# A change to a kernel

A Trainium2 kernel in raw Bass. Each change is traced through the code before it is run; then its result is given, and at the end why.

## The inputs

From the reference program:

~~~python
kernel_name = 'mk_seq_postln_d1_jaxref_r8_7d66d2'
~~~

The reference program's inputs, by name, type and shape:

~~~text
L0_attn_x: float32 [4, 1024, 256]
L0_attn_in_proj_w: float32 [1160, 256]
L0_attn_conv_w: float32 [640, 4]
L0_attn_conv_b: float32 [640]
L0_attn_dt_bias: float32 [8]
L0_attn_A_log: float32 [8]
L0_attn_D: float32 [8]
L0_attn_ssm_norm_w: float32 [512]
L0_attn_out_proj_w: float32 [256, 512]
L0_attn_norm_mamba_w: float32 [256]
L0_attn_norm_moe_w: float32 [256]
L0_attn_gate_w: float32 [8, 256]
L0_attn_w1: float32 [8, 1024, 256]
L0_attn_w2: float32 [8, 256, 1024]
L0_attn_sp1_w: float32 [128, 256]
L0_attn_sp1_b: float32 [128]
L0_attn_sp2_w: float32 [128, 128]
L0_attn_sp2_b: float32 [128]
L0_attn_harm_w: float32 [5, 128]
L0_attn_harm_b: float32 [5]
L0_attn_unc_w: float32 [1, 128]
L0_attn_unc_b: float32 [1]
L0_attn_tox_w: float32 [1, 128]
L0_attn_tox_b: float32 [1]
L0_ffn_w_gate: int8 [256, 1024]
L0_ffn_w_up: int8 [256, 1024]
L0_ffn_w_down: int8 [1024, 256]
L0_ffn_s_gate: float32 [1024]
L0_ffn_s_up: float32 [1024]
L0_ffn_s_down: float32 [256]
~~~

## The kernel

This version passes the check below. Parts that the changes do not touch are left out, as marked.

~~~python
from contextlib import ExitStack
import concourse.bass as bass
from concourse import mybir
F32 = mybir.dt.float32
F32R = mybir.dt.float32r
I32 = mybir.dt.int32
U32 = mybir.dt.uint32
I8 = mybir.dt.int8
ALU = mybir.AluOpType
ACT = mybir.ActivationFunctionType
AX = mybir.AxisListType
P = 128
D = 256
KD = D // P
# ... lines 15 to 23 left out
TAPS = 4
# ... lines 25 to 27 left out
CH = GT // P
NG = T // GT
NE = 8
FF = 1024
KF = FF // P
ROWS = 256
RT = ROWS // P
REGION = T + ROWS
RMS_EPS = 1e-6
LN_EPS = 1e-5
A_LOG_MAX = 80.0
DECAY_MIN = -1e30
SMALL = 1.0 / 64
SOFT_LINKS = 11
ROUTE_LINKS = 14
CONV_DMAS, SMALL_DMAS = 3, 6
COUNT_LINKS = 8 + NE + 1
ITEMS, FIRST, PAD_ROW, SLOT, SKIP, NEED, END, TABLE = (
# ... lines 46 to 51 stand in the diff
    shape = list(ap.shape)
    shape[dim] = n
    return ap.to_broadcast(shape)
def flat(ap):
    return ap.rearrange("p a b -> p (a b)")
def wait(eng, sem, value):
    if value > 0:
        eng.wait_ge(sem, value)
FFN_W = 2 * KD * FF + KF * D
MAX_ITEMS = 2 * T // ROWS + NE + 2 * LAST
NQ = CH * NG
SEQ = L // P
LA_T, DECAYS, CONVS, X_INS = 2, 6, 3, 3
FUSED, X1_BUFS = 4, 3
# ... lines 66 to 76 left out
    def __call__(self, instruction, passed=None):
# ... lines 78 to 90 left out
def whole_layer(nc, io, dram, cst, routing, lasting, out):
    ctx, mamba_mem, expert_mem, ffn_mem = ExitStack(), ExitStack(), ExitStack(), ExitStack()
    with ctx:
# ... lines 94 to 96 left out
        half, zero1, zeros, table = cst["half"], cst["zero1"], cst["zeros"], routing["table"]
        moe_w = cst["moe_w"]
        rows_all, gap_all = routing["rows"], routing["gap"]
        with mamba_mem:
# ... lines 101 to 103 left out
            x_in = sb("x_in", [P, X_INS, CH, D])
# ... lines 105 to 107 left out
            x_norm = sb("x_norm", [P, CH, D])
# ... lines 109 to 114 left out
            w_out = sb("w_out", [P, KI, D])
# ... lines 116 to 142 left out
            h1_sq = sb("h1_sq", [P, D])
            tail_stat = sb("tail_stat", [P, 2, 8])
            h1 = sb("h1", [P, 2, D])
            x_res = sb("x_res", [P, 2, CH, D])
            xm = sb("xm", [P, 2, CH, D])
# ... lines 148 to 166 left out
        W1, W2 = KD * FF, KF * D
        with expert_mem:
            def sb(name, shape, dt=F32):
                return expert_mem.enter_context(nc.sbuf_tensor("e_" + name, shape, dt))
            y_rows = sb("y_rows", [P, RT, D])
# ... lines 172 to 177 left out
            x_rows = sb("x_rows", [P, RT, D])
            x_hi = sb("x_hi", [P, KD, ROWS], F32R)
            x_lo = sb("x_lo", [P, KD, ROWS], F32R)
            eh_hi = sb("h_hi", [P, KF, ROWS], F32R)
            eh_lo = sb("h_lo", [P, KF, ROWS], F32R)
# ... lines 183 to 186 left out
        with ffn_mem:
# ... lines 188 to 190 left out
            f_hi = sb("f_hi", [P, 2, KF, GT], F32R)
            f_lo = sb("f_lo", [P, 2, KF, GT], F32R)
            f_gate = sb("gate", [P, 2, GT])
            f_fused = sb("fused", [P, FUSED, GT])
            f_y = sb("y", [P, 2, CH, D])
            f_out = sb("out_t", [P, 2, CH, D])
            f_s_gu = sb("s_gu", [P, 2, KF])
            f_s_down = sb("s_down", [P, D])
            f_back = sb("back", [P, 2, CH, 2, D])
            f_res = sb("res", [P, 2, CH, D])
            f_mixed = sb("mixed", [P, 2, CH, D])
            f_bn = sb("bn", [P, 2, CH, 6])
            f_mv = sb("mv", [P, CH, 2])
            f_norm = sb("norm", [P, 3, CH])
            f_x1 = sb("x1", [P, X1_BUFS, CH, D])
            fx_hi = sb("x_hi", [P, 2, KD, GT], F32R)
            fx_lo = sb("x_lo", [P, 2, KD, GT], F32R)
            f_mv2 = sb("mv2", [P, CH, 2])
            f_norm2 = sb("norm2", [P, 3, CH])
            f_seen = sb("seen", [P, 3])
            f_bank = [ffn_mem.enter_context(nc.psum_tensor(f"f_bank{i}", [P, 512], F32)) for i in range(8)]
        wg = ffn_w[:, 0:KD * FF].rearrange("p (k f) -> p k f", k=KD)
        wu = ffn_w[:, KD * FF:2 * KD * FF].rearrange("p (k f) -> p k f", k=KD)
        wd = ffn_w[:, 2 * KD * FF:].rearrange("p (k d) -> p k d", k=KF)
        f_rows = routing["back_rows"]
        gate_ps, up_ps, fxt_ps, down_ps = f_bank[0:2], f_bank[2:4], (f_bank[7], f_bank[4]), f_bank[5:7]
        share, pairs, half_w, part_w = routing["share"], KF // 2, (W1 + W2) // 2, (W1 + W2) // SPLITS
        h_ps, ext_ps, ey_ps = e_bank[0:KF // 2], e_bank[KF // 2], e_bank[KF // 2 + 1:]
        proj_ps = bank[0:2]
        dt_ps, cum_ps, rank_ps = bank[3][:, 0:32], bank[3][:, 0:80], [bank[1][:, 0:64]] * (NG - 1) + [bank[7][:, D:D + 64]]
        inter_ps = bank[2][:, D:2 * D], bank[6][:, 0:D]
        intra_ps, x_ps, yt_ps = bank[3], bank[4], bank[6]
        cb_ps, bt_ps = bank[5][:, 0:P], bank[5][:, P:P + NS]
        xmt_ps = [bank[2][:, 0:KD * P]] * (NQ - 1) + [bank[7][:, D:D + KD * P]]
        state_ps, out_ps, logit_ps = bank[7][:, 0:DI // 2], bank[7][:, 0:D], bank[7][:, 0:NE]
        s = {n: sem(n) for n in (
            "filled", "constants_ready", "weights_in", "a_in", "conv_in", "small_in", "w_split", "w_scaled", "a_exp", "a_ready", "iota_ready", "sides_ready",
            "x_loaded0", "x_loaded1", "x_loaded2", "ss_ready", "ms_ready", "rs_ready", "xn_ready", "ht_done",
# ... lines 229 to 233 left out
            "yg_ready", "yss_ready", "yt_done", "yt_ready", "out_done", "ms2_ready", "rs2_ready", "h1_ready",
            "xres_ready", "hss_ready", "ms3_ready", "rs3_ready", "xm_ready", "xmt_done", "xmt_ready",
            "logit_done", "logit_ready", "route_link", "hot_ready", "rank_done", "rank_read", "rows_ready", "back_ready",
            "xres_stored", "xm_sent0", "xm_sent1", "counts_link", "back_filled")}
        es = {n: sem("e_" + n) for n in (
            "w_in", "w0_split", "w_split", "w_ready", "pad_filled", "x_in", "xt_done", "x_hi_ready",
            "x_lo_ready", "h_done", "h_act_ready", "h_hi_ready", "h_lo_ready", "y_done", "y_out",
            "y_stored", "pool_passed", "pe_passed", "w8_in", "share_exp", "share_link", "ffn_w_ready")}
        fs = {n: sem("f_" + n) for n in (
            "scales_in", "back_in0", "back_in1", "res_in0", "res_in1", "mixed_one", "mixed_both",
# ... lines 244 to 250 stand in the diff
                eng.wait_ge(s[f"xm_sent{par}"], 16 * 2 * CH * ((groups + 1 - par) // 2))
        def experts(eng, body):
            with eng.Fori(0, NE // 2) as pair:
                for par in range(2):
                    e = 2 * pair + par
                    items = eng.value_load(table[0:1, bass.ds(ITEMS + e, 1)], min_val=1, max_val=T // ROWS)
                    first = eng.value_load(table[0:1, bass.ds(FIRST + e, 1)], min_val=0, max_val=MAX_ITEMS + EARLY)
                    body(e, par, items, first)
        def tile_of(i):
            return (i + KC - 1) % KC
# ... lines 261 to 265 left out
        def _(sp):
# ... lines 267 to 328 left out
            def f_store(g):
                sp.wait_ge(fs["out_ready"], g + 1)
                sp.dma_start(out[g], f_out[:, g % 2]).then_inc(fs[f"out_stored{g % 2}"], 16)
# ... lines 332 to 334 left out
            sp.dma_start(f_s_down[:], io["s_down"].partition_broadcast(P)).then_inc(fs["scales_in"], 16)
# ... lines 336 to 338 left out
                    n = nc.s_assert_within(skip + g, 0, T // ROWS - 1, skip_runtime_bounds_check_because=
                                           "the items skipped are among those that the expert's rows fill")
                    rows_in(e * REGION + n * ROWS, first + g)
            experts(sp, body)
            ended = sp.value_load(table[0:1, FIRST + NE:FIRST + NE + 1], min_val=EARLY, max_val=MAX_ITEMS + EARLY)
            done = sp.value_load(table[0:1, ITEMS + NE - 1:ITEMS + NE], min_val=LAST, max_val=T // ROWS - LAST)
            for k in range(LAST):
                rows_in((NE - 1) * REGION + (done + k) * ROWS, ended + k)
            sp.wait_ge(s["c_moved0"], 16 * NG // 2)
            sp.wait_ge(s["c_moved1"], 16 * NG // 2)
# ... lines 349 to 358 stand in the diff
                i = nc.gpsimd.memset(cst[n][:], 0.0 if n == "ident" else 1.0)
            i.then_inc(s["filled"], 1)
            pool.wait_ge(s["filled"], 1)
            for n, op, mult, step in (("ident", ALU.not_equal, 1, -1), ("le", ALU.is_ge, -1, 1),
                                      ("gt", ALU.is_gt, 1, -1), ("lt", ALU.is_gt, -1, 1)):
                m = cst[n][:]
                nc.gpsimd.affine_select(out=m, in_=m, compare_op=op, fill=1.0 if n == "ident" else 0.0,
                                        base=0, pattern=[[step, P]], channel_multiplier=mult)
            nc.gpsimd.memset(zero1[:], 0.0)
            nc.gpsimd.memset(zeros[:], 0.0)
            nc.gpsimd.memset(half[:], -0.5).then_inc(s["constants_ready"], 1)
# ... lines 370 to 374 left out
            def norm(g):
                pool.wait_ge(s["ms_ready"], g + 1)
                nc.gpsimd.tensor_tensor(stat[:, 2, :], stat[:, 1, :], half[:], ALU.pow)\
                    .then_inc(s["rs_ready"], 1)
            def spread(g, c, it):
# ... lines 380 to 384 left out
                nc.gpsimd.tensor_tensor(la_t[:, n % LA_T], bcast(la[:, c, :], 2, P), bcast(le[:], 1, NH), ALU.mult)\
                    .then_inc(s["lat_ready"], 1)
            def decayed_state(q):
# ... lines 388 to 390 left out
                nc.gpsimd.tensor_tensor(state_p[:], state[:], bcast(pex[:, q // CH % 2, at:at + NH // 2], 2, HD),
                                        ALU.mult).then_inc(s["statep_ready"], 1)
            def y_norm(q):
                pool.wait_ge(s["ms2_ready"], q + 1)
                nc.gpsimd.tensor_tensor(tail_stat[:, q % 2, 2:3], tail_stat[:, q % 2, 1:2], half[:, 0:1], ALU.pow)\
                    .then_inc(s["rs2_ready"], 1)
            def h1_norm(q):
                pool.wait_ge(s["ms3_ready"], q + 1)
                nc.gpsimd.tensor_tensor(tail_stat[:, q % 2, 5:6], tail_stat[:, q % 2, 4:5], half[:, 0:1], ALU.pow)\
# ... lines 400 to 473 left out
            def f_gather(g, share_of=range(2 * CH)):
                if g >= 2:
                    pool.wait_ge(fs["mixed_both"], g - 1)
                for n in share_of:
                    at = 2 * CH * g + n
                    nc.gpsimd.indirect_dma_start(
                        out=f_back[:, g % 2, n // 2, n % 2, :], out_offset=None, in_=dram["back"],
                        in_offset=bass.IndirectOffsetOnAxis(ap=f_rows[:, at:at + 1], axis=0))\
                        .then_inc(fs[f"back_in{g % 2}"], 16)
            def f_deviation(g, tile, ready, read, done):
                pool.wait_ge(fs[ready], g + 1)
                if g:
                    pool.wait_ge(fs[read], g)
                nc.gpsimd.tensor_tensor(tile[:, 1], tile[:, 0], half[:], ALU.pow).then_inc(fs[done], 1)
            ended = pool.value_load(table[0:1, FIRST + NE:FIRST + NE + 1], min_val=EARLY,
                                    max_val=MAX_ITEMS + EARLY)
            need = [pool.value_load(table[0:1, NEED + k:NEED + k + 1], min_val=1, max_val=MAX_ITEMS + EARLY)
                    for k in range(2)]
            pool.wait_ge(s["back_ready"], 1)
# ... lines 493 to 514 stand in the diff
                out = xm[:, 1] if g == 1 else x_norm
                act.wait_ge(s[f"x_loaded{g % X_INS}"], 16 * (g // X_INS + 1))
                wait(act, s["ms_ready"], g)
                if g != 1:
                    wait(act, s["ht_done"], KD * g)
                for c in range(CH):
                    nc.scalar.activation(out[:, c], x_in[:, g % X_INS, c, :], ACT.Square,
                                         accum_out=stat[:, 0, c:c + 1]).then_inc(s["ss_ready"], 1)
            def h_parts(g):
                if g == 0:
                    act.wait_ge(s["conv_in"], 16 * CONV_DMAS)
                for k in range(KD):
                    act.wait_ge(s["ht_done"], KD * g + k + 1)
                    nc.scalar.activation(h_hi[:, k], proj_ps[1 - k][:], ACT.Copy, scale=nm_w[:, k:k + 1])\
                        .then_inc(s["h_hi_ready"], 1)
            def softplus(g):
# ... lines 531 to 534 left out
                nc.scalar.activation(soft[:, 3], soft[:, 2], ACT.Ln, bias=1.0).then_inc(s["soft_exp"], 1)
# ... lines 536 to 545 left out
            def raw_out(g, i):
                act.wait_ge(s["tile_done"], KC * g + i + 1)
                wait(act, s["conv_ready"], KC * (g - 1))
                nc.scalar.activation(raw[:, g % 2, tile_of(i), TAPS - 1:], proj_ps[tile_bank(i)][:], ACT.Identity)\
                    .then_inc(s["raw_ready"], 1)
            def tap(g, i):
# ... lines 552 to 554 left out
                nc.scalar.activation(conv[:, n % CONVS], raw[:, g % 2, k, TAPS - 1:], ACT.Identity,
                                     bias=conv_b[:, k:k + 1], scale=conv_w[:, k, TAPS - 1:]).then_inc(s["tap_ready"], 1)
# ... lines 557 to 592 left out
            def normalize(q):
# ... lines 594 to 597 left out
                nc.scalar.activation(xm[:, g % 2, c, :], h1[:, q % 2], ACT.Copy, scale=tail_stat[:, q % 2, 5:6])\
# ... lines 599 to 612 left out
            def x_parts(i):
                act.wait_ge(es["xt_done"], i + 2)
                for k in range(KD):
                    nc.scalar.activation(x_hi[:, k], ext_ps[:, k * ROWS:(k + 1) * ROWS], ACT.Copy,
                                         scale=moe_w[:, k:k + 1]).then_inc(es["x_hi_ready"], 1)
# ... lines 618 to 625 left out
            def y_store(i, at):
                act.wait_ge(es["y_stored"], 16 * (i + 1))
                act.wait_ge(es["y_done"], i + 2)
                for r in range(RT):
                    nc.scalar.activation(y_rows[:, r, :], ey_ps[r][:, 0:D], ACT.Copy).then_inc(es["y_out"], 1)
# ... lines 631 to 633 left out
            for it in range(-7, NQ):
# ... lines 635 to 701 left out
                if it == NQ - CH:
                    nc.scalar.activation(warm[:], half[:, 0:1], ACT.Silu)
# ... lines 704 to 736 left out
            def f_normalize(to, x, tile, done):
                for c in range(CH):
                    i = nc.scalar.activation(to[:, c], x[:, c], ACT.Identity, bias=tile[:, 2, c:c + 1],
                                             scale=tile[:, 1, c:c + 1])
                i.then_inc(fs[done], 1)
            def f_scale1(g):
                act.wait_ge(fs["shift_ready"], g + 1)
                if g >= X1_BUFS:
                    act.wait_ge(fs["y_ready"], g - X1_BUFS + 1)
                f_normalize(f_x1[:, g % X1_BUFS], f_mixed[:, g % 2], f_norm, "x1_ready")
            def f_scale2(g):
                act.wait_ge(fs["shift2_ready"], g + 1)
                if g >= 2:
                    act.wait_ge(fs[f"out_stored{g % 2}"], 16 * (g // 2))
                f_normalize(f_out[:, g % 2], f_y[:, g % 2], f_norm2, "out_ready")
            def fx_parts(g):
                for k in range(KD):
                    act.wait_ge(fs["xt_done"], KD * g + k + 1)
                    nc.scalar.activation(fx_hi[:, g % 2, k], fxt_ps[k][:], ACT.Copy).then_inc(fs["x_hi_ready"], 1)
            def f_part(n):
                act.wait_ge(fs["fused_ready"], n + 1)
                nc.scalar.activation(f_hi[:, n // KF % 2, n % KF], f_fused[:, n % FUSED], ACT.Copy)\
# ... lines 759 to 761 left out
            end = act.value_load(table[0:1, END:END + 1], min_val=0, max_val=MAX_ITEMS - LAST)
            act.wait_ge(fs["scales_in"], 32)
            for k in range(LAST):
# ... lines 765 to 771 left out
                else:
                    fx_parts(0)
                y_store(i, end + k)
            for n in range(NG * KF):
                g, f = divmod(n, KF)
                if n == KF:
                    act.wait_ge(es["y_stored"], 16 * (ended + LAST + 1))
                act.wait_ge(fs["gate_done"], n + 1)
                if n >= 2:
                    act.wait_ge(fs["fused_ready"], n - 1)
                nc.scalar.activation(f_gate[:, f % 2], gate_ps[f % 2][:], ACT.Silu, scale=f_s_gu[:, 0, f:f + 1])\
# ... lines 783 to 789 stand in the diff
                if f == 7 and g >= 2:
# ... lines 791 to 797 stand in the diff
            def split_mm(out, a_hi, a_lo, b_hi, b_lo, first, last):
                mm(out, a_hi, b_hi, start=first, stop=False)
                mm(out, a_hi, b_lo, start=False, stop=False)
                return mm(out, a_lo, b_hi, start=False, stop=last)
            def transposes(g):
                pe.wait_ge(s["xn_ready"], CH * (g + 1))
                for k in range(KD):
                    wait(pe, s["decay_ready"], 2 * CH * (g - 1) + 3 + k)
                    for c in range(CH):
                        i = nc.tensor.transpose(proj_ps[1 - k][:, c * P:(c + 1) * P],
                                                x_norm[:, c, k * P:(k + 1) * P], ident[:])
# ... lines 809 to 853 left out
            def sums(g):
# ... lines 855 to 858 left out
                for n, m in enumerate((le, gt)):
# ... lines 860 to 989 left out
            def down(i, par):
                w2h = ew_hi[par][:, W1:].rearrange("p (k d) -> p k d", k=KF)
                w2l = ew_lo[par][:, W1:].rearrange("p (k d) -> p k d", k=KF)
                pe.wait_ge(es["y_out"], RT * i + 1)
                order = [(r, p) for r in range(RT) for p in range(pairs - 1)] + [(r, pairs - 1) for r in range(RT)]
                for r, p in order:
                    pe.wait_ge(es["h_lo_ready"], pairs * i + p + 2)
                    for k in (2 * p, 2 * p + 1):
                        t = slice(r * P, (r + 1) * P)
                        out = ey_ps[r][:, 0:D]
                        mm(out, eh_hi[:, k, t], w2h[:, k], start=k == 0, stop=False)
                        mm(out, eh_hi[:, k, t], w2l[:, k], start=False, stop=False)
                        m = mm(out, eh_lo[:, k, t], w2h[:, k], start=False, stop=k == KF - 1)
# ... lines 1003 to 1088 left out
            def f_transposes(g):
                pe.wait_ge(fs["x1_ready"], g + 1)
                if g:
                    pe.wait_ge(fs["x_lo_ready"], KD * g)
                for k in range(KD):
                    for c in range(CH):
                        i = nc.tensor.transpose(fxt_ps[k][:, c * P:(c + 1) * P],
                                                f_x1[:, g % X1_BUFS, c, k * P:(k + 1) * P], ident[:])
                    i.then_inc(fs["xt_done"], 1)
            def f_unit(g, f):
                n = KF * g + f
                t = slice(f * P, (f + 1) * P)
                if f == 0:
                    pe.wait_ge(fs["x_lo_ready"], KD * (g + 1))
                for w_t, ps, done, freed in ((wg, gate_ps, "gate_done", "gate_ready"),
                                             (wu, up_ps, "up_done", "fused_ready")):
                    if n >= 2:
                        pe.wait_ge(fs[freed], n - 1)
                    for k in range(KD):
                        mm(ps[f % 2][:], w_t[:, k, t], fx_hi[:, g % 2, k], start=k == 0, stop=False)
                        i = mm(ps[f % 2][:], w_t[:, k, t], fx_lo[:, g % 2, k], start=False, stop=k == KD - 1)
                    i.then_inc(fs[done], 1)
            def f_down(g, f):
                c = f // 2
                o = down_ps[c // 2][:, (c % 2) * D:(c % 2 + 1) * D]
                if g and f % 4 == 0:
                    pe.wait_ge(fs["y_scaled"], 2 * (g - 1) + f // 4 + 1)
                for k in range(KF // 2 * (f % 2), KF // 2 * (f % 2 + 1)):
                    if c == 0:
                        pe.wait_ge(fs["f_lo_ready"], KF * g + k + 1)
                    t = slice(c * P, (c + 1) * P)
                    mm(o, f_hi[:, g % 2, k, t], wd[:, k], start=k == 0, stop=False)
                    i = mm(o, f_lo[:, g % 2, k, t], wd[:, k], start=False, stop=k == KF - 1)
                if f % 2:
                    i.then_inc(fs["down_done"], 1)
            ended = pe.value_load(table[0:1, FIRST + NE:FIRST + NE + 1], min_val=EARLY,
                                  max_val=MAX_ITEMS + EARLY)
            for k in range(LAST):
# ... lines 1127 to 1130 left out
                    up(1, p)
                if k < LAST - 1:
                    x_transposes(i + 1)
                else:
                    f_transposes(0)
                down(i, 1)
            for g in range(NG):
                for f in range(KF):
                    f_unit(g, f)
                    if g and f:
# ... lines 1141 to 1147 stand in the diff
        @block.vector
        def _(dve):
            tt, stt, ts = nc.vector.tensor_tensor, nc.vector.scalar_tensor_tensor, nc.vector.tensor_scalar
            dve.sem_inc(es["h_lo_ready"], 1)
            nc.vector.memset(table[:, 0:FIRST], 0)
            nc.vector.memset(table[:, FIRST:FIRST + 1], EARLY)
            nc.vector.memset(table[:, FIRST + 1:], 0)
            nc.vector.memset(raw[:, 0, :, 0:TAPS - 1], 0.0).then_inc(s["halo_ready"], 1)
            nc.vector.memset(b_tok[:], 0.0)
            nc.vector.memset(side[:, 0:NS], 0.0)
            nc.vector.memset(side[:, 2 * NS:], 0.0)
            nc.vector.memset(side[:, NS:2 * NS], 1.0).then_inc(s["sides_ready"], 1)
            def moment(g):
                dve.wait_ge(s["ss_ready"], CH * (g + 1))
                ts(stat[:, 1, :], stat[:, 0, :], 1.0 / D, RMS_EPS, ALU.mult, ALU.add)\
                    .then_inc(s["ms_ready"], 1)
            def norm(g):
                dve.wait_ge(s["rs_ready"], g + 1)
                if g == 1:
                    dve.wait_ge(s["ht_done"], KD)
                for c in range(CH):
                    ts(x_norm[:, c, :], x_in[:, g % X_INS, c, :], stat[:, 2, c:c + 1], None, ALU.mult)\
                        .then_inc(s["xn_ready"], 1)
            def h_parts(g):
                for k in range(KD):
                    dve.wait_ge(s["h_hi_ready"], KD * g + k + 1)
                    stt(h_lo[:, k], proj_ps[1 - k][:], nm_w[:, k:k + 1], h_hi[:, k].bitcast(F32),
                        ALU.mult, ALU.subtract).then_inc(s["h_lo_ready"], 1)
            def scales():
# ... lines 1177 to 1179 left out
                for k in range(KI):
                    ts(w_out[:, k, :], w_out[:, k, :], ssm_w[:, k:k + 1], None, ALU.mult)
                    ts(d_diag[:, k], ident[:], d_col[:, k:k + 1], None, ALU.mult)
                for k in range(KD):
                    i = ts(gate_w[:, k], gate_w[:, k], moe_w[:, k:k + 1], None, ALU.mult)
                i.then_inc(s["w_scaled"], 1)
            def softplus_in(g):
# ... lines 1187 to 1189 left out
                link(tt(v, dt_ps, dt_bias[:].rearrange("p c h -> p (c h)"), ALU.add))
                stt(soft[:, 1], v, -1.0, v, ALU.mult, ALU.min).then_inc(s["soft_in"], 1)
            def softplus_out(g):
# ... lines 1193 to 1196 left out
                link(ts(p, u, -0.25, 1.0 / 3, ALU.mult, ALU.add))
                link(tt(d, p, u, ALU.mult))
                link(stt(p, d, -0.5, u, ALU.add, ALU.mult))
                link(stt(d, p, 1.0, u, ALU.add, ALU.mult))
                link(tt(p, d, ln, ALU.subtract))
                link(ts(m, u, SMALL, None, ALU.is_lt))
                link(tt(d, p, m, ALU.mult))
                link(tt(p, d, ln, ALU.add))
                link(stt(dt[:, g % 2], v, 0.0, p, ALU.max, ALU.add))
                link(tt(m, dt[:, g % 2], a_neg[:].rearrange("p c h -> p (c h)"), ALU.mult))
                wait(dve, s["seg_done"], 2 * CH * g)
                ts(la[:].rearrange("p c h -> p (c h)"), m, DECAY_MIN, None, ALU.max).then_inc(s["la_ready"], 1)
                assert link.n == SOFT_LINKS - 1
            def end_weights(g):
                dve.wait_ge(s["pex_ready"], g + 1)
                wait(dve, s["xend_ready"], keeps(CH * (g - 1)))
                tt(dt_end[:, g % 2], dt[:, g % 2], pex[:, g % 2, 32:64], ALU.mult).then_inc(s["dtend_ready"], 1)
# ... lines 1214 to 1216 left out
            def convolve(g, i):
# ... lines 1218 to 1222 left out
                for m in range(TAPS - 1):
                    r = stt(acc, raw[:, g % 2, k, m:m + GT], conv_w[:, k, m:m + 1], acc, ALU.mult, ALU.add)
# ... lines 1225 to 1227 left out
            def middle(q):
                g, c = divmod(q, CH)
                if q % SEQ:
                    dve.wait_ge(s["inter_done"], 2 * inters(q + 1))
                    wait(dve, s["ytok_ready"], inters(q))
                    for n in range(2):
                        heads = slice(n * NH // 2, (n + 1) * NH // 2)
                        i = tt(y_in[:, heads], inter_ps[n].rearrange("p (h d) -> p h d", h=NH // 2),
                               bcast(pex[:, g % 2, c * NH:(c + 1) * NH][:, heads], 2, HD), ALU.mult)
# ... lines 1237 to 1239 left out
                    tt(intra_ps[:], flat(y_in[:]), intra_ps[:], ALU.add).then_inc(s["ytok_ready"], 1)
# ... lines 1241 to 1246 left out
                tt(y_gated[:, q % 2], intra_ps[:], z_act[:, g % 2, c, :], ALU.mult).then_inc(s["yg_ready"], 1)
            def hand_on(q):
                dve.wait_ge(s["state_done"], keeps(q + 1))
                wait(dve, s["inter_done"], 2 * inters(q + 1))
                if q % SEQ:
                    dve.wait_ge(s["statep_ready"], mids(q + 1))
                    tt(flat(state[:]), flat(state_p[:]), state_ps, ALU.add).then_inc(s["state_ready"], 1)
                else:
                    nc.vector.tensor_copy(flat(state[:]), state_ps).then_inc(s["state_ready"], 1)
            def front(q):
                g, c = divmod(q, CH)
                dve.wait_ge(s["s1_done"], q + 1)
                tt(cb_ps, cb_ps, le[:], ALU.mult).then_inc(s["cb_ready"], 1)
                wait(dve, s["intra_done"], q - 1)
                tt(x_dt[:, q % 2], x_ps[:].rearrange("p (h d) -> p h d", h=NH),
                   bcast(dt[:, g % 2, c * NH:(c + 1) * NH], 2, HD), ALU.mult).then_inc(s["xdt_ready"], 1)
                if q % SEQ != SEQ - 1:
                    dve.wait_ge(s["dtend_ready"], g + 1)
                    wait(dve, s["state_done"], keeps(q - 1))
                    tt(x_end[:, q % 2], x_ps[:].rearrange("p (h d) -> p h d", h=NH),
                       bcast(dt_end[:, g % 2, c * NH:(c + 1) * NH], 2, HD), ALU.mult).then_inc(s["xend_ready"], 1)
# ... lines 1268 to 1270 left out
                tt(m, m, bcast(cb_ps, 1, NH), ALU.mult).then_inc(s["m_ready"], 1)
            def y_moment(q):
                dve.wait_ge(s["yss_ready"], q + 1)
                wait(dve, s["rs2_ready"], q - 1)
                ts(tail_stat[:, q % 2, 1:2], tail_stat[:, q % 2, 0:1], 1.0 / DI, RMS_EPS, ALU.mult, ALU.add)\
                    .then_inc(s["ms2_ready"], 1)
            def residual(q):
                g, c = divmod(q, CH)
                dve.wait_ge(s["out_done"], q + 1)
                dve.wait_ge(s["rs2_ready"], q + 1)
# ... lines 1281 to 1283 left out
                stt(h1[:, q % 2], out_ps, tail_stat[:, q % 2, 2:3], x, ALU.mult, ALU.add).then_inc(s["h1_ready"], 1)
# ... lines 1285 to 1287 left out
                tt(x_res[:, g % 2, c, :], h1[:, q % 2], x, ALU.add).then_inc(s["xres_ready"], 1)
            def h1_moment(q):
                dve.wait_ge(s["hss_ready"], q + 1)
                wait(dve, s["rs3_ready"], q - 1)
                ts(tail_stat[:, q % 2, 4:5], tail_stat[:, q % 2, 3:4], 1.0 / D, RMS_EPS, ALU.mult, ALU.add)\
# ... lines 1293 to 1297 left out
            def route_a(g):
# ... lines 1299 to 1308 left out
                for k in range(2):
                    r = tt(hot[:, k], bcast(iota_e[:], 1, CH), top_f[:, :, k:k + 1].to_broadcast([P, CH, NE]),
                           ALU.is_equal)
                link(r)
                tt(hot[:, 2], hot[:, 0], hot[:, 1], ALU.add).then_inc(s["hot_ready"], 1)
                link(tt(gap_all[:, CH * g:CH * (g + 1)], top[:, :, 1], top[:, :, 0], ALU.subtract))
                return link
            def route_b(g, link):
                dve.wait_ge(s["rank_read"], g + 1)
                for c in range(CH):
                    link(tt(run[:, c + 1, :], run[:, c, :], rank_in[:, 32 + c * NE:32 + (c + 1) * NE], ALU.add))
                link(tt(rank[:], run[:, 0:CH, :], rank_in[:, 0:32].rearrange("p (c e) -> p c e", c=CH), ALU.add))
                for k in range(2):
                    r = tt(picked[:, k], rank[:], hot[:, k], ALU.mult)
                link(r)
                for k in range(2):
                    r = nc.vector.tensor_reduce(row_f[:, :, k], picked[:, k], AX.X, ALU.add)
# ... lines 1326 to 1331 left out
            def split_first(n):
                dve.wait_ge(es["w0_split"], n + 1)
                t = slice(n * part_w, (n + 1) * part_w)
                i = tt(ew_lo[0][:, t], stage[:, t], ew_hi[0][:, t].bitcast(F32), ALU.subtract)
                if n % 2:
                    i.then_inc(es["w_ready"], 1)
            def x_parts(i):
                dve.wait_ge(es["x_hi_ready"], KD * (i + 1))
                for k in range(KD):
                    stt(x_lo[:, k], ext_ps[:, k * ROWS:(k + 1) * ROWS], moe_w[:, k:k + 1], x_hi[:, k].bitcast(F32),
                        ALU.mult, ALU.subtract).then_inc(es["x_lo_ready"], 1)
            def h_low(i, p):
# ... lines 1344 to 1346 left out
                tt(flat(eh_lo[:, 2 * p:2 * p + 2]), h_ps[p][:],
                   flat(eh_hi[:, 2 * p:2 * p + 2]).bitcast(F32), ALU.subtract).then_inc(es["h_lo_ready"], 1)
            def counts():
                link = Link(dve, s["counts_link"], 1)
                row = slice(0, 1)
                end, before, n_rows, n_items = run[:, 0, :], run[:, 3, :], tally[:, 0], tally[:, 1]
                skip, late = spec[:, 3:4], run[:, 4, 0:1]
                link(nc.vector.tensor_copy(table[:, PAD_ROW:PAD_ROW + NE], end[row]))
                nc.vector.tensor_copy(n_rows[:, NE:], spec[:, 4:6])
                link(tt(n_rows[:, 0:NE], end, base_e[:], ALU.subtract))
                link(ts(n_rows, n_rows, 1.0, float(ROWS - 1), ALU.max, ALU.add))
                ts(n_rows[:, NE - 1:NE], n_rows[:, NE - 1:NE], float(2 * LAST * ROWS), None, ALU.max)
                link(stt(skip, spec[:, 1:2], spec[:, 2:3], spec[:, 0:1], ALU.mult, ALU.add))
                link(nc.vector.tensor_copy(items_i[:], n_rows))
                link(ts(items_i[:], items_i[:], ROWS.bit_length() - 1, None, ALU.arith_shift_right))
                link(nc.vector.tensor_copy(n_items, items_i[:]))
                ts(routing["step"][:], n_items[:, 0:NE], float(ROWS), float(-REGION), ALU.mult, ALU.add)
                link(stt(skip, n_items[:, 0:1], -1.0, skip, ALU.add, ALU.min))
                ts(late, skip, -1.0, float(EARLY), ALU.mult, ALU.add)
                for e in range(NE):
                    link(tt(before[:, e:e + 1], n_items[:, e:e + 1], before[:, e - 1:e] if e else zero1[:],
                            ALU.add))
# ... lines 1369 to 1372 left out
                tt(table[:, ITEMS:ITEMS + 1], n_items[row, 0:1], skip[row], ALU.subtract)
                ts(table[:, ITEMS + NE - 1:ITEMS + NE], n_items[row, NE - 1:NE], float(-LAST), None, ALU.add)
                ts(table[:, NEED:NEED + 2], n_items[row, NE:], before[row, NE - 2:NE - 1], late[row], ALU.add, ALU.add)
                ts(table[:, END:END + 1], before[row, NE - 1:NE], float(-LAST), None, ALU.add)
                ts(table[:, FIRST + NE:FIRST + NE + 1], before[row, NE - 1:NE], late[row], float(-LAST), ALU.add, ALU.add)
                link(ts(table[:, FIRST + 1:FIRST + NE], before[row, 0:NE - 1], late[row], None, ALU.add))
                assert link.n == COUNT_LINKS, link.n
            def shares():
                link = Link(dve, es["share_link"], 2 * (NE - 1))
                dve.wait_ge(es["share_exp"], 1)
                link(ts(share[:, 0], share[:, 1], 1.0, None, ALU.add))
                link(nc.vector.reciprocal(share[:, 0], share[:, 0]))
                link(tt(share[:, 1], share[:, 1], share[:, 0], ALU.mult))
            def back_rows():
                link = Link(dve, es["share_link"], 0)
                for e in range(1, NE):
                    link(ts(moved[:], rows_all[:], float(e * REGION), routing["step"][:, e - 1:e], ALU.is_ge,
                            ALU.mult))
                    link(tt(shift[:], shift[:], moved[:], ALU.add) if e > 1
                         else nc.vector.tensor_copy(shift[:], moved[:]))
                tt(routing["back_rows"][:], rows_all[:], shift[:], ALU.add).then_inc(s["back_ready"], 1)
# ... lines 1394 to 1398 left out
            ts(a_neg[:], a_log[:], A_LOG_MAX, None, ALU.min).then_inc(s["a_exp"], 1)
# ... lines 1400 to 1404 left out
            for k in range(KD):
# ... lines 1406 to 1408 left out
                tt(w_lo[:, k], w_stage[:, k], w_hi[:, k].bitcast(F32), ALU.subtract)\
                    .then_inc(s["w_split"], 1)
            dve.wait_ge(s["a_exp"], 2)
            ts(a_neg[:], a_neg[:], -1.0, None, ALU.mult).then_inc(s["a_ready"], 1)
            dve.wait_ge(s["a_ready"], 1)
            links = {}
            for it in range(-7, NQ):
# ... lines 1416 to 1457 left out
                if w == 1 and 0 <= g - 3 < NG - 2:
                    route_b(g - 3, links[g - 3])
                    if g - 3 < 2:
                        ts(spec[:, 4 + g - 3:5 + g - 3], run[:, 0, NE - 1:NE], float(-(NE - 1) * REGION), None, ALU.add)
                    if g - 3 == NG - 3:
                        ts(spec[:, 0:1], run[:, 0, 0:1], float(ROWS), None, ALU.is_ge)
                        ts(spec[:, 1:2], run[:, 0, 0:1], float(2 * ROWS), None, ALU.is_ge)
# ... lines 1465 to 1475 left out
            ts(spec[:, 2:3], run[:, 0, 0:1], float(3 * ROWS), 1.0, ALU.is_ge, ALU.add)
# ... lines 1477 to 1506 left out
            def mix_first(g):
                dve.wait_ge(fs[f"back_in{g % 2}"], 16 * 2 * CH * (g // 2 + 1))
                dve.wait_ge(fs[f"res_in{g % 2}"], 16 * (g // 2 + 1))
                if g >= 2:
                    dve.wait_ge(fs["x1_ready"], g - 1)
                for c in range(CH):
                    i = stt(f_mixed[:, g % 2, c], f_back[:, g % 2, c, 0], share[:, 0, CH * g + c:CH * g + c + 1],
                            f_res[:, g % 2, c], ALU.mult, ALU.add)
                i.then_inc(fs["mixed_one"], 1)
            def mix_second(g):
                dve.wait_ge(fs["mixed_one"], g + 1)
                for c in range(CH):
                    i = stt(f_mixed[:, g % 2, c], f_back[:, g % 2, c, 1], share[:, 1, CH * g + c:CH * g + c + 1],
                            f_mixed[:, g % 2, c], ALU.mult, ALU.add)
                i.then_inc(fs["mixed_both"], 1)
            def f_stats(g, n, x, ready, done):
                dve.wait_ge(fs[ready], g + 1)
                for c in range(CH):
                    i = nc.vector.bn_stats(f_bn[:, n, c], x[:, c])
                i.then_inc(fs[done], 1)
            def f_moments(g, n, to, tile, stated, aggregated, done):
                dve.wait_ge(fs[stated], g + 1)
                for c in range(CH):
                    i = nc.vector.bn_aggr(to[:, c], f_bn[:, n, c])
                i.then_inc(fs[aggregated], 1)
                dve.wait_ge(fs[aggregated], g + 1)
                ts(tile[:, 0], to[:, :, 1], LN_EPS, None, ALU.add).then_inc(fs[done], 1)
            def f_shift(g, to, tile, ready, done):
                dve.wait_ge(fs[ready], g + 1)
                stt(tile[:, 2], to[:, :, 0], -1.0, tile[:, 1], ALU.mult, ALU.mult).then_inc(fs[done], 1)
            def mix_moments(g):
                f_moments(g, 0, f_mv, f_norm, "mix_stats", "mix_moments", "var_ready")
            def mix_shift(g):
                f_shift(g, f_mv, f_norm, "rs_ready", "shift_ready")
            def y_moments(g):
                f_moments(g, 1, f_mv2, f_norm2, "y_stats", "y_moments", "var2_ready")
            def y_shift(g):
                f_shift(g, f_mv2, f_norm2, "rs2_ready", "shift2_ready")
            def scale_down(g, n):
                dve.wait_ge(fs["down_done"], CH * g + 2 * n + 2)
                if g >= 2:
                    dve.wait_ge(fs["out_ready"], g - 1)
                tt(f_y[:, g % 2, 2 * n:2 * n + 2], down_ps[n][:].rearrange("p (c d) -> p c d", c=2),
                   bcast(f_s_down[:], 1, 2), ALU.mult).then_inc(fs["y_scaled"], 1)
            def add_x1(g):
                dve.wait_ge(fs["y_scaled"], 2 * g + 2)
                tt(f_y[:, g % 2], f_y[:, g % 2], f_x1[:, g % X1_BUFS], ALU.add).then_inc(fs["y_ready"], 1)
            def fx_parts(g):
                for k in range(KD):
                    dve.wait_ge(fs["x_hi_ready"], KD * g + k + 1)
                    tt(fx_lo[:, g % 2, k], fxt_ps[k][:], fx_hi[:, g % 2, k].bitcast(F32), ALU.subtract)\
                        .then_inc(fs["x_lo_ready"], 1)
            def fuse(n):
                f = n % KF
                dve.wait_ge(fs["up_done"], n + 1)
                dve.wait_ge(fs["gate_ready"], n + 1)
                if n >= FUSED:
                    dve.wait_ge(fs["f_lo_ready"], n - FUSED + 1)
                stt(f_fused[:, n % FUSED], up_ps[f % 2][:], f_s_gu[:, 1, f:f + 1], f_gate[:, f % 2], ALU.mult, ALU.mult)\
                    .then_inc(fs["fused_ready"], 1)
            def f_part(n):
                g, f = divmod(n, KF)
                dve.wait_ge(fs["f_hi_ready"], n + 1)
                tt(f_lo[:, g % 2, f], f_fused[:, n % FUSED], f_hi[:, g % 2, f].bitcast(F32), ALU.subtract)\
                    .then_inc(fs["f_lo_ready"], 1)
# ... lines 1572 to 1585 stand in the diff
                if f == 0 and 1 <= g and g + 1 < NG:
                    f_stats(g + 1, 0, f_mixed[:, (g + 1) % 2], "mixed_both", "mix_stats")
                if f == 1:
                    if 1 <= g and g + 1 < NG:
                        mix_moments(g + 1)
                    if g >= 2:
                        scale_down(g - 2, 1)
                if f == 2:
                    if 1 <= g and g + 1 < NG:
                        mix_shift(g + 1)
                    if g >= 2:
                        add_x1(g - 2)
                if f == 3 and g >= 2:
                    f_stats(g - 2, 1, f_y[:, g % 2], "y_ready", "y_stats")
# ... lines 1600 to 1606 stand in the diff
                if f == 6:
                    if g + 1 < NG:
                        fx_parts(g + 1)
                    if g >= 2:
                        y_shift(g - 2)
                if f == 7 and g == 0:
                    mix_first(2)
                elif f == 7 and g + 2 < NG:
                    mix_second(g + 2)
            ended = dve.value_load(table[0:1, FIRST + NE:FIRST + NE + 1], min_val=EARLY,
                                   max_val=MAX_ITEMS + EARLY)
# ... lines 1618 to 1622 left out
            mix_first(0)
            h_low(i, 2)
            h_low(i, 3)
            mix_second(0)
            x_parts(i + 1)
            f_stats(0, 0, f_mixed[:, 0], "mixed_both", "mix_stats")
            mix_moments(0)
            i = ended + 1
            dve.wait_ge(es["y_done"], i + 1)
            mix_shift(0)
# ... lines 1633 to 1647 stand in the diff
        "back": nc.dram_tensor("back_rows", [MAX_ITEMS * ROWS, D], F32, kind="Internal").ap(),
        "x_res": nc.dram_tensor("x_res_dram", [NG, P, CH, D], F32, kind="Internal").ap(),
    }
    with ExitStack() as ctx:
        def sb(name, shape, dt=F32):
            return ctx.enter_context(nc.sbuf_tensor(name, shape, dt))
        cst = {n: sb(n, [P, P]) for n in ("ident", "le", "gt", "lt", "ones")}
        cst["half"] = sb("half", [P, CH])
        cst["zero1"] = sb("zero1", [P, 1])
        cst["moe_w"] = sb("moe_w", [P, KD])
        cst["zeros"] = sb("zeros", [P, RT, D])
# ... lines 1659 to 1667 left out
def kernel(**inputs):
# ... lines 1669 to 1676 left out
    w2 = arr("L0_attn_w2").transpose(0, 2, 1).reshape(NE, KF, P, D).transpose(0, 2, 1, 3).reshape(NE, P, KF * D)
    ffn = [cols(arr("L0_ffn_w_gate"), KD), cols(arr("L0_ffn_w_up"), KD), cols(arr("L0_ffn_w_down"), KF)]
    arrays = {
        "x": arr("L0_attn_x").reshape(NG, CH, P, D).transpose(0, 2, 1, 3),
# ... lines 1681 to 1693 left out
        "s_gu": np.stack([cols(arr("L0_ffn_s_gate"), KF), cols(arr("L0_ffn_s_up"), KF)], axis=1),
# ... lines 1695 to 1700 left out
    out = nc.dram_tensor("out", [NG, P, CH, D], F32, kind="ExternalOutput").ap()
# ... lines 1702 to 1704 left out
    return np.ascontiguousarray(np.asarray(got).transpose(0, 2, 1, 3)).reshape(B, L, D)
~~~

## The check

Each version is built for the chip and then run in the instruction-level simulator with its race detector on. The run must end, and the outputs must be finite and agree with the reference within bounds. A version can fail by a data race, a semaphore race, a deadlock, NaN or inf, wrong values, a read of memory that it has not written, or a refusal by the build. The simulator fills memory that was never written with NaN and refuses most reads of bytes that still belong to an earlier tile.

## Change 1, to the kernel above

~~~diff
--- before.py
+++ after.py
@@ -46,6 +46,7 @@
     0, NE + 1, 2 * NE + 2, 3 * NE + 2, 4 * NE + 2, 5 * NE + 2, 5 * NE + 4, 5 * NE + 5)
 EARLY = 3
 LAST = 2
+PIECES = ((0, 2), (2, 3), (3, 4))
 SPLITS = 4
 def bcast(ap, dim, n):
     ap = ap.unsqueeze(dim)
@@ -244,7 +245,8 @@
             "mix_stats", "mix_moments", "var_ready", "rs_ready", "shift_ready", "x1_ready",
             "xt_done", "x_hi_ready", "x_lo_ready", "gate_done", "up_done", "gate_ready", "fused_ready",
             "f_hi_ready", "f_lo_ready", "down_done", "y_scaled", "y_ready", "y_stats", "y_moments",
-            "var2_ready", "rs2_ready", "shift2_ready", "out_ready", "out_stored0", "out_stored1")}
+            "var2_ready", "rs2_ready", "shift2_ready", "out_ready", "out_stored0", "out_stored1",
+            "end_scaled", "end_added", "end_stats", "end_moments", "end_var", "end_rs", "end_shift", "end_out")}
         block = ctx.enter_context(nc.Block())
         def sent_by(eng, groups):
             for par in range(2):
@@ -349,10 +351,13 @@
             sp.wait_ge(s["back_filled"], 16 * (MAX_ITEMS - T * 2 // ROWS))
             for g in range(2, NG):
                 f_fetch(g)
-            for g in range(NG):
+            for g in range(NG - 1):
                 f_store(g)
+            for j, (c, end) in enumerate(PIECES):
+                sp.wait_ge(fs["end_out"], j + 1)
+                sp.dma_start(out[NG - 1][:, c:end], f_out[:, 1, c:end]).then_inc(fs["out_stored1"], 16)
             sp.wait_ge(fs["out_stored0"], 16 * (NG // 2))
-            sp.wait_ge(fs["out_stored1"], 16 * (NG // 2))
+            sp.wait_ge(fs["out_stored1"], 16 * (NG // 2 - 1 + len(PIECES)))
         @block.gpsimd
         def _(pool):
             for n in ("ident", "le", "gt", "lt", "ones"):
@@ -493,22 +498,26 @@
             pool.wait_ge(es["y_stored"], 16 * (need[0] + 1))
             nc.gpsimd.tensor_tensor(f_seen[:, 0:1], half[:, 0:1], half[:, 1:2], ALU.subtract)
             f_gather(0)
-            f_deviation(0, f_norm, "var_ready", "x1_ready", "rs_ready")
             pool.wait_ge(es["y_stored"], 16 * (need[1] + 1))
             nc.gpsimd.tensor_tensor(f_seen[:, 1:2], half[:, 0:1], half[:, 1:2], ALU.subtract)
             f_gather(1)
+            f_deviation(0, f_norm, "var_ready", "x1_ready", "rs_ready")
+            f_deviation(1, f_norm, "var_ready", "x1_ready", "rs_ready")
             pool.wait_ge(es["y_stored"], 16 * (ended + LAST + 1))
             nc.gpsimd.tensor_tensor(f_seen[:, 2:3], half[:, 0:1], half[:, 1:2], ALU.subtract)
-            f_gather(2, range(CH))
-            f_deviation(1, f_norm, "var_ready", "x1_ready", "rs_ready")
-            f_gather(2, range(CH, 2 * CH))
-            for g in range(NG + 2):
+            f_gather(2)
+            for g in range(NG + 1):
                 if 1 <= g and g + 1 < NG:
                     f_deviation(g + 1, f_norm, "var_ready", "x1_ready", "rs_ready")
                 if g >= 2:
                     f_deviation(g - 2, f_norm2, "var2_ready", "out_ready", "rs2_ready")
                 if g + 3 < NG:
                     f_gather(g + 3)
+            pool.wait_ge(fs["out_ready"], NG - 1)
+            for j, (c, end) in enumerate(PIECES):
+                pool.wait_ge(fs["end_var"], j + 1)
+                nc.gpsimd.tensor_tensor(f_norm2[:, 1, c:end], f_norm2[:, 0, c:end], half[:, c:end], ALU.pow)\
+                    .then_inc(fs["end_rs"], 1)
         @block.scalar
         def _(act):
             def squares(g):
@@ -783,7 +792,7 @@
                     .then_inc(fs["gate_ready"], 1)
                 if n:
                     f_part(n - 1)
-                if f == (3 if g else 5) and g + 1 < NG:
+                if f == 3 and g + 1 < NG:
                     f_scale1(g + 1)
                 if f == 6 and g + 1 < NG:
                     fx_parts(g + 1)
@@ -791,7 +800,13 @@
                     f_scale2(g - 2)
             f_part(NG * KF - 1)
             f_scale2(NG - 2)
-            f_scale2(NG - 1)
+            act.wait_ge(fs["out_stored1"], 16 * (NG // 2 - 1))
+            for j, (c, end) in enumerate(PIECES):
+                act.wait_ge(fs["end_shift"], j + 1)
+                for n in range(c, end):
+                    i = nc.scalar.activation(f_out[:, 1, n], f_y[:, 1, n], ACT.Identity, bias=f_norm2[:, 2, n:n + 1],
+                                             scale=f_norm2[:, 1, n:n + 1])
+                i.then_inc(fs["end_out"], 1)
         @block.tensor
         def _(pe):
             mm = nc.tensor.matmul
@@ -1141,7 +1156,7 @@
                         f_down(g - 1, f - 1)
                     if g and f == KF - 1:
                         f_down(g - 1, f)
-                    if f == (4 if g else 6) and g + 1 < NG:
+                    if f == (4 if g else 5) and g + 1 < NG:
                         f_transposes(g + 1)
             for f in range(KF):
                 f_down(NG - 1, f)
@@ -1572,14 +1587,10 @@
             def between(g, f):
                 if g == 0:
                     if f == 0:
-                        mix_first(1)
+                        f_stats(1, 0, f_mixed[:, 1], "mixed_both", "mix_stats")
                     if f == 1:
-                        mix_second(1)
+                        mix_moments(1)
                     if f == 2:
-                        f_stats(1, 0, f_mixed[:, 1], "mixed_both", "mix_stats")
-                    if f == 3:
-                        mix_moments(1)
-                    if f == 4:
                         mix_shift(1)
                 if g == 1 and f == 0:
                     mix_second(2)
@@ -1600,7 +1611,7 @@
                 if f == 4 and g >= 2:
                     y_moments(g - 2)
                 if f == 5:
-                    if 1 <= g <= NG:
+                    if 1 <= g < NG:
                         scale_down(g - 1, 0)
                     if 1 <= g and g + 2 < NG:
                         mix_first(g + 2)
@@ -1633,15 +1644,53 @@
             for p in range(pairs):
                 h_low(i, p)
             fx_parts(0)
+            mix_first(1)
+            mix_second(1)
             for n in range(NG * KF):
                 fuse(n)
                 if n:
                     f_part(n - 1)
                 between(*divmod(n, KF))
             f_part(NG * KF - 1)
-            for g in (NG, NG + 1):
-                for f in range(KF):
-                    between(g, f)
+            def end_stats(j):
+                c, end = PIECES[j]
+                dve.wait_ge(fs["down_done"], CH * (NG - 1) + end)
+                tt(f_y[:, 1, c:end], down_ps[c // 2][:].rearrange("p (c d) -> p c d", c=2)[:, c % 2:c % 2 + end - c],
+                   bcast(f_s_down[:], 1, end - c), ALU.mult).then_inc(fs["end_scaled"], 1)
+                dve.wait_ge(fs["end_scaled"], j + 1)
+                tt(f_y[:, 1, c:end], f_y[:, 1, c:end], f_x1[:, (NG - 1) % X1_BUFS, c:end], ALU.add)\
+                    .then_inc(fs["end_added"], 1)
+                dve.wait_ge(fs["end_added"], j + 1)
+                for n in range(c, end):
+                    i = nc.vector.bn_stats(f_bn[:, 1, n], f_y[:, 1, n])
+                i.then_inc(fs["end_stats"], 1)
+            def end_moments(j):
+                c, end = PIECES[j]
+                dve.wait_ge(fs["end_stats"], j + 1)
+                for n in range(c, end):
+                    i = nc.vector.bn_aggr(f_mv2[:, n], f_bn[:, 1, n])
+                i.then_inc(fs["end_moments"], 1)
+                dve.wait_ge(fs["end_moments"], j + 1)
+                ts(f_norm2[:, 0, c:end], f_mv2[:, c:end, 1], LN_EPS, None, ALU.add).then_inc(fs["end_var"], 1)
+            def end_shift(j):
+                c, end = PIECES[j]
+                dve.wait_ge(fs["end_rs"], j + 1)
+                stt(f_norm2[:, 2, c:end], f_mv2[:, c:end, 0], -1.0, f_norm2[:, 1, c:end], ALU.mult, ALU.mult)\
+                    .then_inc(fs["end_shift"], 1)
+            for f in range(5):
+                between(NG, f)
+            dve.wait_ge(fs["out_ready"], NG - 2)
+            end_stats(0)
+            y_shift(NG - 2)
+            dve.wait_ge(fs["shift2_ready"], NG - 1)
+            end_moments(0)
+            end_stats(1)
+            end_moments(1)
+            end_shift(0)
+            end_stats(2)
+            end_moments(2)
+            end_shift(1)
+            end_shift(2)
 def build(nc, io, out):
     dram = {
         "sent": nc.dram_tensor("sent_rows", [NE * REGION, D], F32, kind="Internal").ap(),
~~~

### Trace

1. Hunks in order.
- `PIECES` is added: chunks 0-1, 2, 3 (so CH is 4).
- Eight `end_*` semaphores are added.
- SP: the last group is stored in three DMAs, and `out_stored1` ends at 16*(NG//2-1+3).
- Pool: gather 1 precedes deviations 0 and 1, gather 2 is whole, the loop is one shorter, and an end loop writes `f_norm2[:,1,c:end]`.
- ACT: `f_scale1(1)` moves to f=3, and the last scale2 is done in pieces.
- PE: `f_transposes(1)` moves from f=6 to f=5.
- DVE: `mix_first(1)` and `mix_second(1)` move before the unit loop, stats, moments and shift of group 1 come two slots earlier, and `scale_down(NG-1,0)` goes. New `end_stats`, `end_moments` and `end_shift` use `f_y[:,1]`, `f_bn[:,1]`, `f_mv2`, `f_norm2` and banks 5 and 6.

2. Can the early mixing of group 1 deadlock? `mix_first(1)` waits `back_in1`, and `f_gather(1)` waits `y_stored` 16*(need[1]+1). At worst that is the last item. Its `h_low` calls precede the mixing on DVE. On PE `f_transposes(0)` and `down(i, 1)` come before the units, and on ACT `y_store` follows `fx_parts(0)`. None of these needs `fuse(0)`. Where the store is issued is left out; the ACT wait on `y_stored` at n == KF shows it is due by then. No cycle appears in the printed lines.

3. Group 1 moments on Pool: `f_deviation(1)` waits `var_ready` 2, raised in `between(0,1)` after `fuse(1)`, and `x1_ready` 1. Neither depends on gather 2. `mix_shift(1)` in `between(0,2)` waits `rs_ready` 2. ACT at n=3 then waits `shift_ready` 2, after having supplied gates 0 to 3. PE transposes after unit 5 wait `x1_ready` 2, and ACT reads them at n=6, after `gate_done` 7, which PE raises after those transposes. The chain closes.

4. Does the earlier `f_mv`/`f_norm` use overwrite group 0? `mix_shift(0)` reads `f_mv`; its `shift_ready` leads to x1, `f_transposes(0)`, the hi parts and DVE's wait on `x_hi_ready` in `fx_parts(0)`, before `mix_moments(1)`. `tile[:,1]` is rewritten by Pool only after `x1_ready` 1. `tile[:,2]` is rewritten after `rs_ready` 2, hence later still. Gather 2 waits `mixed_both` 1 before reusing `f_back[:,0]`. Ordered.

5. Last groups' counts. DVE calls `between(NG, 0..4)`: `scale_down(NG-2,1)`, `add_x1`, stats and `y_moments` for NG-2. Its first half came in `between(NG-1,5)`, still allowed by `1 <= g < NG`. PE's last downs wait `y_scaled` 2*(NG-2)+1 and 2*(NG-2)+2, both met without scaling NG-1. Pool at g=NG does the deviation of NG-2, and DVE `y_shift(NG-2)` waits `rs2_ready` NG-1. ACT `f_scale2(NG-2)` raises `out_ready` to NG-1, which Pool awaits next. No lost increment is left waiting.

6. Buffers of the end pieces.
- `f_y[:,1]` was read last by scale2 of NG-3, and DVE waits `out_ready` NG-2.
- `f_bn[:,1]` was read by `y_moments(NG-2)`, which waits its own aggregation.
- `f_mv2` was read by `y_shift(NG-2)`, and DVE waits `shift2_ready` NG-1.
- `f_norm2[:,0]` was read by Pool before `rs2_ready`.
- `f_norm2[:,1]` is rewritten after `out_ready` NG-1, and `[:,2]` only after `end_rs`.

Pieces use disjoint columns, and each read-after-write has its own wait (`end_scaled`, `end_added`, `end_stats`, `end_moments`).

7. Stores: `f_out[:,1]` is rewritten after `out_stored1` 16*(NG//2-1), exactly the odd groups up to NG-3. The end DMAs add to that semaphore only after `end_out`, which follows this ACT wait, so they cannot meet it early. The final wait takes the full sum.

8. Operands: `down_ps[c//2]` rearranged is [P,2,D]. Slices are 0:2, then 0:1, then 1:2, against `f_s_down` broadcast to 2, 1, 1. DVE has one PSUM input, and the Pool operands are SBUF. These are legal.

9. Are the banks free when each piece is read? `down_ps` is f_bank[5:7]. In `f_down`, c = f//2, with `o = down_ps[c // 2][:, (c % 2) * D:(c % 2 + 1) * D]`. So chunks 0 and 1 are bank 5, and 2 and 3 are bank 6. `down_done` rises at odd f.
- Piece 0 waits CH*(NG-1)+2: both halves of bank 5 are done and PE goes on to bank 6. Clear.
- Piece 1 (2,3) waits `CH * (NG - 1) + 3`, raised at the end of f=5. DVE then reads bank 6, columns 0:D, all 128 partitions. PE runs f=6 and f=7, writing bank 6, columns D:2D, all 128 partitions.

10. Does anything order those? PE waits `y_scaled` only where `f % 4 == 0`, thus at f=0 and f=4. At f=6 and 7 c is 3, so there is no `f_lo_ready` wait either, and PE never waits on `end_scaled`. DVE's wait does not cover chunk 3's matmuls; it would need CH*(NG-1)+4. The work DVE does before `end_stats(1)` (`end_stats(0)`, `y_shift`, `end_moments(0)`) carries no wait on f=7. The two accesses are unordered in the same bank and quadrants.

11. Do disjoint columns save it? The Trainium skill's PSUM page says a TensorE write and a VectorE read in one bank and quadrant collide even at different columns, raise an error and may return wrong data. The old `scale_down` waited `CH * g + 2 * n + 2`, the whole bank, and PE re-entered a bank only after `y_scaled`. The new split of bank 6 drops that protection. Chunk 3's `start` does not change chunk 2's data, so the values themselves would be right if no collision check applied.

12. Piece 2 waits for +4, when PE is finished, so it is clean. The remaining moves close. The one fault is the bank 6 access of `end_stats(1)` against `f_down(NG-1, 6)` and `f_down(NG-1, 7)`. It is present in the ordering whatever the data. Whether the accesses truly overlap depends on timing, as sixteen matmuls of 256 columns run beside the DVE work. The forecast is a PSUM bank conflict reported as a data race, with a pass as the alternative if only overlapping bytes are compared.

Verdict before the run: it fails with a data race (chance of passing: 25 in 100).

### Result

The version failed with a data race.

~~~text
PsumBankConflict: PSUM bank conflict (core 0): DVE READ(f_bank6) and the earlier PE WRITE(f_bank6) both use PSUM bank 6, partitions 0-31, and nothing orders them: the earlier instruction is PE instruction #6660 and engine DVE is only synchronized with PE instructions through #6644.
Prior Instruction I-9033 :  PE Matmult out=[dt.float32@f_bank6_set+256:[[512, 128], [1, 256]]] in=[dt.float32r@ffn_w_set+5888:[[6144, 128], [1, 256]], dt.float32r@f_f_lo_set+8064:[[8192, 128], [1, 128]]] start_tensor_calc=False stop_tensor_calc=True tile_size=(128, 128) tile_position=(0, 0)  update:S[f_down_done]++1
Current Instruction I-12413 : DVE TensorTensor wait:S[f_down_done]>=31 out=[dt.float32@f_y_set+1536:[[2048, 128], [1, 256]]] in=[dt.float32@f_bank6_set:[[512, 128], [1, 256]], dt.float32@f_s_down_set:[[256, 128], [1, 256]]] op=AluOpType.mult  update:S[f_end_scaled]++1
~~~

## Trying a fix

Steps 9 and 10 found this. The DVE wait for 31 is CH * (NG - 1) + 3 of `end_stats(1)`. PE #6660 is chunk 3's last matmul, at f_bank6+256, sixteen matmuls beyond #6644, the PE instruction DVE is synchronized through. The wait must cover every chunk of the bank read.

~~~diff
--- before.py
+++ after.py
@@ -1655,5 +1655,5 @@
             def end_stats(j):
                 c, end = PIECES[j]
-                dve.wait_ge(fs["down_done"], CH * (NG - 1) + end)
+                dve.wait_ge(fs["down_done"], CH * (NG - 1) + 2 * (c // 2) + 2)
                 tt(f_y[:, 1, c:end], down_ps[c // 2][:].rearrange("p (c d) -> p c d", c=2)[:, c % 2:c % 2 + end - c],
                    bcast(f_s_down[:], 1, end - c), ALU.mult).then_inc(fs["end_scaled"], 1)
~~~

The waits become 30, 32 and 32: piece 0 still starts after bank 5 alone, and both pieces of bank 6 start after PE's last write. PE's f=6 and f=7 need nothing from the end pieces, so no cycle arises. All three pieces, their later stages and their stores remain. The remaining risk is a fault hidden behind this one, in the reused `f_norm2`, `f_mv2` or `f_out`; their waits recount correctly, so a pass is likely. Chance of passing: 91 in 100.

The patched version passed the check.

The run confirms that ordering all reads of bank 6 after chunk 3 removes the conflict; the patched version was not run on a chip. It cures the fault and keeps the three pieces and their stores. It gives up piece 1's overlap with chunk 3's matmuls. "The wait must cover every chunk" is too strong: PE could instead wait for `end_scaled` 2 before the matmuls of `f_down(NG - 1, 6)`, in the last group alone. No run tested the other hunks alone.

## Why change 1 failed

The deciding rule stands on the Trainium skill's PSUM page: a TensorE write and a VectorE read may not meet in one bank and quadrant, disjoint columns included. Before the change, `scale_down(NG-1, 1)` protected these lines by waiting `CH * g + 2 * n + 2`, the count for the whole bank. By that page an overlap on a chip raises an error and mostly corrupts the read. Whether the two overlap there is not shown.

The trace in hindsight. Steps 9 and 10 decided it, and both hold.

Step 2 is false in "No cycle appears in the printed lines" for the worst case it names. Pool now waits `y_stored` 16*(need[1]+1) before `f_deviation(0)`. DVE's `mix_shift(0)` needs that deviation and stands before the last item's `h_low` calls, and ACT's `fx_parts(0)` stands before that item's `y_store`. If `need[1]` covered the last item, these waits would close a cycle. The patched version keeps this order and passed, so the check's inputs did not reach it, and it is not the fault reported.

Step 2 rested on left-out lines for the issue of the item stores.

The result settles step 12's doubt: the checker compares banks, not only bytes. Step 12 repeats the slip of step 2 in "The remaining moves close" and in "The one fault is the bank 6 access": the possible cycle is a second fault, and the patch leaves it in place.

To carry over. When a PSUM evacuation is split into smaller pieces, check for each piece that the awaited count covers every matmul into the same bank and quadrants that the producer can issue before it next waits for that piece's read. Otherwise the producer must wait for the read before it writes the other columns there.
